# A change to a kernel

A Trainium2 kernel in raw Bass. Each change is traced through the code before it is run; then its result is given, and at the end why.

## The inputs

The reference program's inputs, by name, type and shape:

~~~text
x: float32 [16, 256, 128]
ctx_1024: float32 [16, 64, 128]
L0_xattn_Wq: float32 [128, 128]
L0_xattn_bq: float32 [128]
L0_xattn_Wk: float32 [128, 128]
L0_xattn_bk: float32 [128]
L0_xattn_Wv: float32 [128, 128]
L0_xattn_bv: float32 [128]
L0_xattn_Wo: float32 [128, 128]
L0_xattn_bo: float32 [128]
L0_ffn_Wr: float32 [128, 8]
L0_ffn_br: float32 [8]
L0_ffn_W1: float32 [8, 128, 512]
L0_ffn_b1: float32 [8, 512]
L0_ffn_W2: float32 [8, 512, 128]
L0_ffn_b2: float32 [8, 128]
~~~

## The kernel

This version passes the check below. Parts that the changes do not touch are left out, as marked.

~~~python
import numpy as np
import concourse.bass as bass
from concourse import mybir
from contextlib import ExitStack
F32 = mybir.dt.float32
F32R = mybir.dt.float32r
U32 = mybir.dt.uint32
ALU = mybir.AluOpType
ACT = mybir.ActivationFunctionType
AX_X = mybir.AxisListType.X
P = 128
HEADS = 16
SLOTS = 4
EPS = 1e-5
_WIDTHS = [("ident", P), ("wq_t", P), ("wk_t", P), ("wr", 8), ("bq_col", 1), ("bk_col", 1), ("head_mask", SLOTS),
           ("half_mask", 2), ("max_rows", 2), ("v_fill", 32), ("wv_t", P), ("wo_t", P),
           ("bv_rep", P), ("bo_row", P), ("br_row", 8)]
COL = {}
_at = 0
for _name, _w in _WIDTHS:
    COL[_name] = (_at, _at + _w)
    _at += _w
CONST_W = _at
FIRST_W = COL["wv_t"][0]
def xattn_moe_kernel(nc, x, ctx_t, consts, experts, out):
    B, TOK, D = x.shape
    KEYS = ctx_t.shape[2]
    QT = TOK // P
    HD = D // HEADS
    FC = 4
    F = FC * P
    NE = experts.shape[0]
    HALF = P // 2
    GROUPS = 4
    PAIRS = HEADS // 2
    SCALE = 1.0 / float(np.sqrt(np.float32(HD)))
    assert D == P and QT == 2 and 2 * KEYS == P and HD == 8 and SLOTS == 4 and B == 16
    with ExitStack() as ctx:
        def sb(name, shape, dt=F32):
            return ctx.enter_context(nc.sbuf_tensor(name, shape, dt))
        def psum(name):
            return ctx.enter_context(nc.psum_tensor(name, [P, 2, TOK], F32))
        def sem(name):
            return ctx.enter_context(nc.semaphore(name))
        QB = 3
# ... lines 46 to 48 left out
        minus_half = sb("minus_half", [P, QT])
        minus_one = sb("minus_one", [P, QT])
        eps_sb = sb("eps_sb", [P, QT])
        zeros = sb("zeros", [P, TOK])
        table_in = sb("table_in", [P, QT])
        stats1 = sb("stats1", [P, 2, QT, 6])
        mv1 = sb("mv1", [P, B, QT, 2])
        rstd1 = sb("rstd1", [P, B, QT, 1])
        ve1 = sb("ve1", [P, B, QT, 1])
        nm1 = sb("nm1", [P, B, QT, 1])
        shift1 = sb("shift1", [P, B, QT, 1])
        stats2 = sb("stats2", [P, 2, QT, 6])
        mv2 = sb("mv2", [P, 2, QT, 2])
        rstd2 = sb("rstd2", [P, 2, QT, 1])
        ve2 = sb("ve2", [P, 2, QT, 1])
        xn1 = sb("xn1", [P, B, QT, D])
        xn1_t = sb("xn1_t", [P, TOK])
        q_parts = sb("q_parts", [P, 2, 2, TOK], F32R)
        q_stack = sb("q_stack", [P, QB, SLOTS, TOK], F32R)
        k_parts = sb("k_parts", [P, 2, B * KEYS], F32R)
        k_stack = sb("k_stack", [P, SLOTS, B * KEYS])
        k_all = sb("k_all", [P, SLOTS, B * KEYS], F32R)
        k_diag = sb("k_diag", [P, SLOTS, B, 2, KEYS], F32R)
        v_all = sb("v_all", [P, B, PAIRS, 2 * HD, 2])
        negmax = sb("negmax", [P, 2, QT, HEADS])
        negmax_t = sb("negmax_t", [HEADS, 2, TOK], F32R)
        probs_t = sb("probs_t", [P, PAIRS, TOK])
        heads_sb = sb("heads_sb", [P, 2, TOK])
        numer = sb("numer", [P, 2, TOK])
        denom = sb("denom", [P, 2, TOK])
        inv_sum = sb("inv_sum", [P, TOK])
        attn_t = sb("attn_t", [P, TOK])
        bo_all = sb("bo_all", [P, D])
        x_bo = sb("x_bo", [P, 2, QT, D])
        x1 = sb("x1", [P, 4, QT, D])
        x1_b2 = sb("x1_b2", [P, 2, QT, D])
        xn2 = sb("xn2", [P, 2, QT, D])
        xn2_t = sb("xn2_t", [P, 3, TOK])
        tok_sum = sb("tok_sum", [P, 2])
        route = sb("route", [1, NE])
        route_top = sb("route_top", [1, 8])
        expert_id = sb("expert_id", [1, 2, 8], U32)
        EW = F + FC + F + D
        ew = sb("ew", [P, 3, EW])
        hid_t = sb("hid_t", [P, 2, FC, TOK])
        y_sb = sb("y_sb", [P, 2, QT, D])
        bank_a, bank_b, bank_c, bank_d, bank_e, bank_f, bank_g, bank_q = [psum(f"bank_{k}") for k in "abcdefgq"]
        MAX_BANK = [bank_a, bank_b, bank_c, bank_d]
        SCORE_BANK = [bank_e, bank_f, bank_a, bank_b]
        UP_BANK = [bank_c, bank_d]
        def const(name):
            a, b = COL[name]
            return cst[:, a:b]
        def const_col(name, k):
            a = COL[name][0] + k
            return cst[:, a:a + 1]
        def b1_of(par, c):
            return ew[:, par, F + c:F + c + 1]
        def w2_of(par, c):
            return ew[:, par, F + FC + c * D:F + FC + (c + 1) * D]
        def b2_of(par):
            return ew[:, par, F + FC + F:EW]
        def flat(bank):
            return bank.rearrange("p a t -> p (a t)")
        XLOADS = [0, 1, 2, 4, 10, B]
        PIECE = 4
        CLOADS = [0, 4, 8, B]
        STATS_AT = {-3: (0,), -2: (1,), 0: (2, 3), 1: (4, 5), 2: (6, 7), **{t: (t + 5,) for t in range(3, B - 5)}}
        SCALE_AT = {-3: ((0, 1),), -2: ((1, 2),), 0: ((2, 3),), 1: ((3, 4),), 2: ((4, 6),), 3: ((6, 8),),
                    **{t: ((t + 4, t + 5),) for t in range(4, B - 4)}}
        XN_AT = {1: (3,), 2: (4,), 3: (5,), 4: (6, 7), **{t: (t + 3,) for t in range(5, B - 3)}}
        LATE = 1
        ENDING = 2
        VLATE = 4
        FILLERS = {3: 2}
        RAMP = 5
        def late(n):
            return n < LATE
        def ending(n):
            return n >= ENDING
        ON_DVE = 2
        x_in = [sem(f"x_in{k}") for k in range(len(XLOADS) - 1)]
        cst_in = [sem(f"cst_in{k}") for k in range(2)]
        ctx_in = [sem(f"ctx_in{k}") for k in range(len(CLOADS) - 1)]
        kstack_in = [sem(f"kstack_in{k}") for k in range(3)]
        qstack_in = [sem(f"qstack_in{k}") for k in range(QB)]
        max_in = [sem(f"max_in{k}") for k in range(QB)]
        up_in = [sem(f"up_in{k}") for k in range(3)]
        down_in = [sem(f"down_in{k}") for k in range(3)]
        y_out = [sem(f"y_out{k}") for k in range(2)]
        numer_in = sem("numer_in")
        denom_in = sem("denom_in")
        qzero_done = sem("qzero_done")
        qzero_pool = sem("qzero_pool")
        klo_done = sem("klo_done")
        kall_dve = sem("kall_dve")
        kzero_dve = sem("kzero_dve")
        xn1_dve = sem("xn1_dve")
        bo_done = sem("bo_done")
        st1_raw = sem("st1_raw")
        st1_done = sem("st1_done")
        max_done = sem("max_done")
        qlo_done = sem("qlo_done")
        inv_done = sem("inv_done")
        x1_done = sem("x1_done")
        st2_raw = sem("st2_raw")
        st2_done = sem("st2_done")
        route_done = sem("route_done")
        top_done = sem("top_done")
        id_done = sem("id_done")
        y_done = sem("y_done")
        khi_done = sem("khi_done")
        kall_act = sem("kall_act")
        v_act = sem("v_act")
        xn1_act = sem("xn1_act")
        xn1t_done = sem("xn1t_done")
        qhi_done = sem("qhi_done")
        maxt_done = sem("maxt_done")
        hid_done = sem("hid_done")
        exp_done = sem("exp_done")
        heads_out = sem("heads_out")
        xn2t_done = sem("xn2t_done")
        k_proj = sem("k_proj")
        v_proj = sem("v_proj")
        bv_proj = sem("bv_proj")
        tr1_done = sem("tr1_done")
        q_proj = sem("q_proj")
        smax_done = sem("smax_done")
        tmax_done = sem("tmax_done")
        s_done = sem("s_done")
        pv_done = sem("pv_done")
        o_proj = sem("o_proj")
        tr2_done = sem("tr2_done")
        logit_done = sem("logit_done")
        up_done = sem("up_done")
        down_done = sem("down_done")
        zeros_set = sem("zeros_set")
        half_set = sem("half_set")
        kzero_pool = sem("kzero_pool")
        nm1_done = sem("nm1_done")
        shift1_done = sem("shift1_done")
        kdiag_done = sem("kdiag_done")
        vfill_done = sem("vfill_done")
        ve1_done = sem("ve1_done")
        rstd1_done = sem("rstd1_done")
        ve2_done = sem("ve2_done")
        rstd2_done = sem("rstd2_done")
        xn2_done = sem("xn2_done")
        xn2_dve = sem("xn2_dve")
        attn_done = sem("attn_done")
        xbo_done = sem("xbo_done")
        x1b2_done = sem("x1b2_done")
        STEPS = range(-3, B + 6)
        def maxt_bank(n):
            return bank_d if n < RAMP else bank_f
        LAST = B - 1
        def due(t, k):
            return [n for n in range(B) if n + k - (n == LAST and k >= 2) == t]
        def split2(n):
            return max(n + 1 - (B - 2), 0)
        def up_bank(n, half):
            return (bank_a, bank_b)[half] if n == LAST else UP_BANK[half]
        def down_bank(n):
            return bank_e if n == LAST else bank_g
        def live(n):
            return 0 <= n < B
        KGROUPS = [(0, PIECE), (PIECE, 2 * PIECE), (2 * PIECE, B)]
        def k_bank(g):
            return flat(bank_f) if g == 2 else bank_g[:, 1, :]
        def k_cols(g):
            return slice(KGROUPS[g][0] * KEYS, KGROUPS[g][1] * KEYS)
        def v_bank(c):
            return bank_g[:, c // 3, :]
        def cols_of(c):
            return slice(c * PIECE * KEYS, (c + 1) * PIECE * KEYS)
        block = ctx.enter_context(nc.Block())
        @block.sync
        def _(sp):
            def load_x(k):
                a, b = XLOADS[k], XLOADS[k + 1]
                sp.dma_start(x_sb[:, a:b], x[a:b].rearrange("b (p q) d -> p b q d", q=QT)).then_inc(x_in[k], 16)
# ... lines 230 to 233 left out
            def stack_k(g):
                cols = k_cols(g)
                if g == 0:
                    sp.wait_ge(kzero_dve, 1)
                else:
                    sp.wait_ge(kzero_pool, 1)
                sp.wait_ge(khi_done, g + 1)
                for row in range(2):
                    sp.dma_start(k_stack[row::4, :, cols], k_parts[:, 0, cols].bitcast(F32)
                                 ).then_inc(kstack_in[g], 16)
                sp.wait_ge(klo_done, g + 1)
                sp.dma_start(k_stack[2::4, :, cols], k_parts[:, 1, cols].bitcast(F32)).then_inc(kstack_in[g], 16)
            def stack_q_high(n):
                buf = n % QB
                sp.wait_ge(qhi_done, n + 1)
                if n <= 1:
                    sp.wait_ge(qzero_done, n + 1)
                if n == 2:
                    sp.wait_ge(qzero_pool, 1)
                if n >= QB:
                    sp.wait_ge(s_done, GROUPS * (n - QB + 1))
                for row in (0, 2):
                    sp.dma_start(q_stack[row::4, buf].bitcast(F32), q_parts[:, n % 2, 0, :].bitcast(F32)
                                 ).then_inc(qstack_in[buf], 16)
            def stack_q_low(n):
                buf = n % QB
                sp.wait_ge(qlo_done, n + 1)
                sp.dma_start(q_stack[1::4, buf].bitcast(F32), q_parts[:, n % 2, 1, :].bitcast(F32)
                             ).then_inc(qstack_in[buf], 16)
            def stack_max(n):
                buf = n % QB
                sp.wait_ge(maxt_done, n + 1)
                if n >= QB:
                    sp.wait_ge(s_done, GROUPS * (n - QB + 1))
                sp.dma_start(q_stack[3::32, buf].bitcast(F32), negmax_t[:, n % 2, :].bitcast(F32)
                             ).then_inc(max_in[buf], 16)
            def split_heads(n):
                sp.wait_ge(heads_out, n + 1)
                if n >= 2:
                    sp.wait_ge(inv_done, n - 1)
                sp.dma_start(denom[:, n % 2], heads_sb[1::2]).then_inc(denom_in, 16)
                if n >= 2:
                    sp.wait_ge(attn_done, n - 1)
                sp.dma_start(numer[:, n % 2], heads_sb[0::2]).then_inc(numer_in, 16)
            def load_expert(n):
                buf = n % 3
                sp.wait_ge(id_done, n + 1)
                if n >= 3:
                    sp.wait_ge(down_done, n - 2)
                    sp.wait_ge(x1b2_done, n - 2)
                e = sp.value_load(expert_id[0:1, n % 2, 0:1], min_val=0, max_val=NE - 1)
                for a, b, landed in ((0, F + FC, up_in), (F + FC, EW, down_in)):
                    sp.dma_start(ew[:, buf, a:b], experts[bass.ds(e, 1), :, a:b].rearrange("o p c -> p (o c)")
                                 ).then_inc(landed[buf], 16)
            def store_y(n):
                par = n % 2
                sp.wait_ge(y_done, n + 1)
                sp.dma_start(out[n:n + 1].rearrange("b (p q) d -> p (b q d)", q=QT),
                             y_sb[:, par].rearrange("p q d -> p (q d)")).then_inc(y_out[par], 16)
            for t in STEPS:
                for n in due(t, 6):
                    store_y(n)
                if live(t - 2) and t - 2 < LAST:
                    split_heads(t - 2)
                if live(t + 1) and t < RAMP:
                    stack_q_high(t + 1)
                for n in due(t, 4):
# ... lines 301 to 304 left out
                if live(t):
                    stack_max(t)
                if live(t + 1) and t >= RAMP:
                    stack_q_high(t + 1)
                if live(t + 1):
# ... lines 310 to 325 left out
        def _(pool):
# ... lines 327 to 331 left out
            def zero_q():
                nc.gpsimd.memset(q_stack[:, 2].bitcast(F32), 0.0).then_inc(qzero_pool, 1)
            def scale1(a, b):
                group = slice(a, b)
                def like(c):
                    return c[:].unsqueeze(1).unsqueeze(3).to_broadcast([P, b - a, QT, 1])
# ... lines 338 to 350 left out
            def norm2(n):
# ... lines 352 to 359 left out
                if n >= 2:
                    pool.wait_ge(tr2_done, n - 1)
                for q in range(1 if split2(n) else QT):
                    nc.gpsimd.tensor_scalar(xn2[:, par, q, :], x1[:, n % 4, q, :], mv2[:, par, q, 0:1],
                                            rstd2[:, par, q, :], ALU.subtract, ALU.mult).then_inc(xn2_done, 1)
            def diag_k(c, h):
                some = slice(PIECE * c, PIECE * (c + 1))
                pool.wait_ge(kstack_in[min(c, 2)], 16 * 3)
                nc.gpsimd.tensor_scalar(k_diag[:, :, some, h, :],
                                        k_stack[:, :, cols_of(c)].rearrange("p s (b k) -> p s b k", k=KEYS),
                                        const_col("half_mask", h), const_col("max_rows", h), ALU.mult, ALU.add
                                        ).then_inc(kdiag_done, 1)
            def fill_v(c):
                mine = v_all[:, PIECE * c:PIECE * (c + 1)].rearrange("p b c r k -> p (b c) (r k)")
                nc.gpsimd.tensor_copy(mine, const("v_fill").unsqueeze(1).to_broadcast([P, PIECE * PAIRS, 32])
                                      ).then_inc(vfill_done, 1)
            def add_bo(n):
                if n == 0:
                    pool.wait_ge(bo_done, 1)
                if n >= 2:
                    pool.wait_ge(x1_done, n - 1)
                nc.gpsimd.tensor_tensor(x_bo[:, n % 2], x_sb[:, n],
                                        bo_all[:].unsqueeze(1).to_broadcast([P, QT, D]), ALU.add
                                        ).then_inc(xbo_done, 1)
            def normalise_heads(n):
                pool.wait_ge(inv_done, n + 1)
                pool.wait_ge(numer_in, 16 * (n + 1))
                if n >= 1:
                    pool.wait_ge(o_proj, n)
                nc.gpsimd.tensor_tensor(attn_t[:], numer[:, n % 2], inv_sum[:], ALU.mult).then_inc(attn_done, 1)
            def add_b2(n):
                pool.wait_ge(down_in[n % 3], 16 * (n // 3 + 1))
                if n >= 2:
                    pool.wait_ge(y_done, n - 1)
                nc.gpsimd.tensor_tensor(x1_b2[:, n % 2], x1[:, n % 4], b2_of(n % 3).unsqueeze(1).to_broadcast([P, QT, D]),
                                        ALU.add).then_inc(x1b2_done, 1)
            pool.wait_ge(half_set, 3)
            for t in STEPS:
                if t == 0:
                    pool.wait_ge(xn1_dve, 2 * QT)
                    zero_q()
                    fill_v(0)
                    diag_k(0, 0)
                    diag_k(0, 1)
                if t == 1:
                    fill_v(1)
                if t == 2:
                    fill_v(2)
                    fill_v(3)
                if live(t - 3) and t - 3 < LAST:
                    normalise_heads(t - 3)
                for n in due(t, 5):
                    if RAMP < t < LAST + 2:
                        add_b2(n)
                for a, b in SCALE_AT.get(t, ()):
                    scale1(a, b)
                for n in due(t, 2):
                    add_bo(n)
                if live(t - 3) and t - 3 < LAST:
                    norm2(t - 3)
                for n in due(t, 5):
                    if t <= RAMP or t >= LAST + 2:
                        add_b2(n)
                if t == LAST + 2:
                    norm2(LAST)
                if t == 1:
                    diag_k(1, 0)
                    diag_k(1, 1)
                if t in (5, 6, 7, 8):
                    diag_k((t - 1) // 2, (t - 1) % 2)
        @block.scalar
        def _(act):
            act.dma_start(cst[:, 0:FIRST_W], consts[:, 0:FIRST_W]).then_inc(cst_in[0], 16)
            act.dma_start(cst[:, FIRST_W:], consts[:, FIRST_W:]).then_inc(cst_in[1], 16)
            for k in (1, 2):
                some = slice(CLOADS[k], CLOADS[k + 1])
                act.dma_start(ctx_sb[:, some], ctx_t[some].rearrange("b p k -> p b k")).then_inc(ctx_in[k], 16)
            act.wait_ge(half_set, 1)
            nc.scalar.activation(table_in[:], minus_half[:], ACT.Exp)
            def high_k(g):
                act.wait_ge(k_proj, g + 1)
                nc.scalar.activation(k_parts[:, 0, k_cols(g)], k_bank(g), ACT.Identity, bias=const("bk_col")
                                     ).then_inc(khi_done, 1)
            def place_k(c, slots):
                act.wait_ge(khi_done, min(c, 2) + 1)
                for m in slots:
                    nc.scalar.activation(k_all[:, m, cols_of(c)], k_parts[:, 0, cols_of(c)].bitcast(F32), ACT.Copy,
                                         scale=const_col("head_mask", m)).then_inc(kall_act, 1)
            def v_of(c):
                act.wait_ge(v_proj, max(c + 1, 4) if c >= 2 else c + 1)
                act.wait_ge(vfill_done, c + 1)
                for h in range(2):
                    rows = slice(HALF * h, HALF * (h + 1))
                    mine = v_all[rows, PIECE * c:PIECE * (c + 1)].rearrange("p b c r k -> p (b c) r k")
                    nc.scalar.copy(mine[:, :, HD * h:HD * (h + 1), 0],
                                   v_bank(c)[rows].rearrange("p (c d) -> p c d", d=HD)).then_inc(v_act, 1)
            def normalise_x(n):
                act.wait_ge(shift1_done, n + 1 - ON_DVE)
                for q in range(QT):
                    nc.scalar.activation(xn1[:, n, q, :], x_sb[:, n, q, :], ACT.Identity, bias=shift1[:, n, q, :],
                                         scale=rstd1[:, n, q, :]).then_inc(xn1_act, 1)
            def high_q(n):
                par = n % 2
                act.wait_ge(q_proj, n + 1)
                if n >= 2:
                    act.wait_ge(qstack_in[(n - 2) % QB], 48 * ((n - 2) // QB + 1))
                    act.wait_ge(smax_done, n - 1)
                nc.scalar.activation(q_parts[:, par, 0, :], bank_q[:, 1, :], ACT.Identity,
                                     bias=const("bq_col")).then_inc(qhi_done, 1)
            def exp_group(n, g):
                act.wait_ge(s_done, GROUPS * n + g + 1)
                if g == 0 and n >= 1:
                    act.wait_ge(pv_done, n)
                nc.scalar.activation(probs_t[:, 2 * g:2 * g + 2, :], SCORE_BANK[g][:], ACT.Exp,
                                     scale=SCALE).then_inc(exp_done, 1)
            def copy_heads(n):
                act.wait_ge(pv_done, n + 1)
                if n >= 1:
                    act.wait_ge(numer_in, 16 * n)
                    act.wait_ge(denom_in, 16 * n)
                nc.scalar.copy(heads_sb[:], bank_a[:] if n == LAST else bank_g[:]).then_inc(heads_out, 1)
            def xn2_transposed(n):
                par = n % 2
                act.wait_ge(tr2_done, n + 1)
                if n >= 2:
                    act.wait_ge(logit_done, n - 1)
                if n >= 3:
                    act.wait_ge(up_done, 2 * (n - 2))
                nc.scalar.activation(xn2_t[:, n % 3, :], bank_f[:, 0, :], ACT.Identity,
                                     accum_out=tok_sum[:, par:par + 1]).then_inc(xn2t_done, 1)
            def max_transposed(n):
                par = n % 2
                act.wait_ge(tmax_done, n + 1)
                if n >= 2:
                    act.wait_ge(max_in[(n - 2) % QB], 16 * ((n - 2) // QB + 1))
                nc.scalar.copy(negmax_t[:, par, :], maxt_bank(n)[0:HEADS, 0, :]).then_inc(maxt_done, 1)
            def xn1_transposed(n):
                act.wait_ge(tr1_done, n + 1)
                if n >= 1:
                    act.wait_ge(q_proj, n)
                nc.scalar.copy(xn1_t[:], bank_e[:, 0, :]).then_inc(xn1t_done, 1)
            def relu(n, half):
                if half == 0:
                    act.wait_ge(up_in[n % 3], 16 * (n // 3 + 1))
                    if n >= 2:
                        act.wait_ge(down_done, n - 1)
                for c in (2 * half, 2 * half + 1):
                    act.wait_ge(up_done, 2 * n + half + 1)
                    nc.scalar.activation(hid_t[:, n % 2, c, :], up_bank(n, half)[:, c % 2, :], ACT.Relu,
                                         bias=b1_of(n % 3, c)).then_inc(hid_done, 1)
            for t in STEPS:
                if t == -2:
                    high_k(0)
                    place_k(0, (3,))
                if live(t - 4) and not late(t - 4) and not ending(t - 4):
                    xn2_transposed(t - 4)
                if live(t - 2) and t - 2 != LAST:
                    copy_heads(t - 2)
                if live(t + 1) and t < RAMP:
                    xn1_transposed(t + 1)
                    high_q(t + 1)
                if t == 0:
                    high_k(1)
                if live(t - 4) and late(t - 4):
                    xn2_transposed(t - 4)
                if live(t - 1):
                    exp_group(t - 1, 0)
                    exp_group(t - 1, 1)
                if live(t) and t < RAMP:
                    max_transposed(t)
                if live(t - 1):
                    exp_group(t - 1, 2)
                    exp_group(t - 1, 3)
                if t == 0:
                    v_of(0)
                    normalise_x(2)
                    high_k(2)
                    place_k(1, range(SLOTS))
                if t == 1:
                    v_of(1)
                if t == VLATE:
                    v_of(2)
                    v_of(3)
                if live(t + 1) and t >= RAMP:
                    high_q(t + 1)
                if live(t) and t >= RAMP:
                    max_transposed(t)
                for n in due(t, 5):
                    relu(n, 0)
                    if t == LAST + 3:
                        xn2_transposed(LAST)
                    relu(n, 1)
                if t == LAST + 1:
                    copy_heads(LAST)
                for n in XN_AT.get(t, ()):
                    normalise_x(n)
                if live(t + 2) and t >= RAMP - 1:
                    xn1_transposed(t + 2)
                if t in (5, 6):
                    place_k(2, (2 * t - 10, 2 * t - 9))
                if t in (7, 8):
                    place_k(3, (2 * t - 14, 2 * t - 13))
                if live(t - 3) and ending(t - 3) and t - 3 < LAST:
                    xn2_transposed(t - 3)
        @block.tensor
        def _(pe):
            ident = const("ident")
            def keep_busy(bank, times):
                for _ in range(times):
                    nc.tensor.matmul(bank[:, 1, :], zeros[:, 0:P], zeros[:], start=True, stop=True)
            pe.wait_ge(zeros_set, 1)
            keep_busy(bank_f, 4)
            pe.wait_ge(cst_in[0], 16)
            def project_k(g):
                pe.wait_ge(ctx_in[g], 16)
                if g == 1:
                    pe.wait_ge(klo_done, 1)
                if g == 2:
                    pe.wait_ge(bo_done, 1)
                nc.tensor.matmul(k_bank(g), const("wk_t"), ctx_sb[:, KGROUPS[g][0]:KGROUPS[g][1]],
                                 start=True, stop=True).then_inc(k_proj, 1)
            def project_v(c):
                if c == 0:
                    pe.wait_ge(cst_in[1], 16)
                    pe.wait_ge(klo_done, 2)
                if c == 1:
                    pe.wait_ge(klo_done, 2)
                    pe.wait_ge(v_act, 2)
                if c == 2:
                    pe.wait_ge(heads_out, VLATE - 1)
                    pe.wait_ge(x1_done, VLATE - 2)
                for k in range(PIECE):
                    for h in range(2):
                        mm = nc.tensor.matmul(v_bank(c)[HALF * h:HALF * (h + 1), k * HALF:(k + 1) * HALF],
                                              ctx_sb[:, PIECE * c + k, :], const("wv_t")[:, HALF * h:HALF * (h + 1)],
                                              start=True, stop=True, tile_position=(0, HALF * h))
                mm.then_inc(v_proj, 1)
            def project_bv():
                pe.wait_ge(cst_in[1], 16)
                nc.tensor.matmul(bank_f[:, 0, 0:P], const("bv_rep"), const("wo_t"), start=True, stop=True
                                 ).then_inc(bv_proj, 1)
            def scores_for_max(n):
                par = n % 2
                pe.wait_ge(qhi_done, n + 1)
                pe.wait_ge(kall_dve, 1)
                pe.wait_ge(kall_act, 4 * (n // PIECE) + 1)
                if n >= 1:
                    pe.wait_ge(max_done, 4 * n)
                if 1 <= n <= RAMP:
                    pe.wait_ge(maxt_done, n)
                if n >= 2:
                    pe.wait_ge(exp_done, GROUPS * (n - 1))
                if n >= 6:
                    pe.wait_ge(hid_done, 4 * (n - 5))
                for q in range(QT):
                    for tile in range(4):
                        rows = slice(32 * tile, 32 * (tile + 1))
                        mm = nc.tensor.matmul(MAX_BANK[tile][:, q, :], q_parts[rows, par, 0, q * P:(q + 1) * P],
                                              k_all[rows, :, n * KEYS:(n + 1) * KEYS], start=True, stop=True,
                                              tile_position=(32 * tile, 0))
                mm.then_inc(smax_done, 1)
            def heads_product(n):
                if n == LAST:
                    bank = bank_a
                else:
                    bank = bank_g
                if live(n - 4) and n != LAST:
                    pe.wait_ge(y_done, n - 3)
                elif live(n - 2):
                    pe.wait_ge(x1_done, n - 1)
                if 1 <= n < LAST:
                    pe.wait_ge(heads_out, n)
                if n == 0:
                    pe.wait_ge(v_act, 4)
                if n == VLATE - 1:
                    pe.wait_ge(v_act, 8)
                pe.wait_ge(exp_done, GROUPS * (n + 1))
                for c in range(PAIRS):
                    tile, a = c % 4, c // 4
                    mm = nc.tensor.matmul(bank[32 * tile:32 * (tile + 1), a, :],
                                          v_all[:, n, c].rearrange("p r k -> p (r k)"), probs_t[:, c, :],
                                          start=True, stop=True, tile_position=(0, 32 * tile))
                mm.then_inc(pv_done, 1)
            def logits(n):
                par = n % 2
                pe.wait_ge(xn2t_done, n + 1)
                if late(n) and n + 4 < RAMP:
                    pe.wait_ge(qlo_done, n + 6)
                elif live(n + 4):
                    pe.wait_ge(qlo_done, n + 5)
                if n >= 1:
                    pe.wait_ge(route_done, n)
                nc.tensor.matmul(bank_q[0:1, 0, 0:NE], tok_sum[:, par:par + 1], const("wr"),
                                 start=True, stop=True).then_inc(logit_done, 1)
            def scores_t(n):
                buf = n % QB
                pe.wait_ge(qstack_in[buf], 48 * (n // QB + 1))
                pe.wait_ge(max_in[buf], 16 * (n // QB + 1))
                if n < 3 * PIECE:
                    pe.wait_ge(kdiag_done, 2 * (n // PIECE + 1))
                else:
                    pe.wait_ge(kdiag_done, 8)
                if n == 0:
                    pe.wait_ge(klo_done, 3)
                pe.wait_ge(xn1t_done, min(n + 3, B))
                for shalf in range(2):
                    if shalf == 0 and n >= 3:
                        pe.wait_ge(xn2t_done, n - 2)
                    if shalf == 1 and live(n + 1):
                        pe.wait_ge(max_done, 4 * (n + 1) + 2)
                    for low in range(2):
                        for i in range(2):
                            rows = slice(HALF * i, HALF * (i + 1))
                            slot = 2 * shalf + low
                            mm = nc.tensor.matmul(SCORE_BANK[2 * shalf + i][:, low, :],
                                                  k_diag[rows, slot, n].rearrange("p h k -> p (h k)"),
                                                  q_stack[rows, buf, slot, :], start=True, stop=True)
                            if low == 1:
                                mm.then_inc(s_done, 1)
            def project_o(n):
                pe.wait_ge(attn_done, n + 1)
                if n + 1 < LAST:
                    pe.wait_ge(heads_out, n + 2)
                elif n < LAST:
                    pe.wait_ge(y_done, n - 2)
                else:
                    pe.wait_ge(exp_done, GROUPS * B)
                bank = bank_b if n == LAST else bank_g
                for q in range(QT):
                    mm = nc.tensor.matmul(bank[:, 0, q * P:(q + 1) * P], attn_t[:, q * P:(q + 1) * P],
                                          const("wo_t"), start=True, stop=True)
                mm.then_inc(o_proj, 1)
            def project_q(n):
                pe.wait_ge(xn1t_done, n + 1)
                if n >= 1:
                    pe.wait_ge(qlo_done, n)
                if n <= RAMP:
                    if live(n - 6):
                        pe.wait_ge(route_done, n - 5)
                elif live(n - 5):
                    pe.wait_ge(route_done, n - 4)
                nc.tensor.matmul(bank_q[:, 1, :], const("wq_t"), xn1_t[:], start=True, stop=True
                                 ).then_inc(q_proj, 1)
            def transpose_max(n):
                par = n % 2
                pe.wait_ge(max_done, 4 * (n + 1))
                if n >= RAMP:
                    pe.wait_ge(exp_done, GROUPS * (n - 1) + 2)
                for q in range(QT):
                    mm = nc.tensor.transpose(maxt_bank(n)[0:HEADS, 0, q * P:(q + 1) * P], negmax[:, par, q, :], ident)
                mm.then_inc(tmax_done, 1)
            def up(n, half):
                if half == 0:
                    pe.wait_ge(up_in[n % 3], 16 * (n // 3 + 1))
                if live(n + 5):
                    pe.wait_ge(max_done, 4 * (n + 5) + 3 + half)
                elif n == LAST:
                    pe.wait_ge(heads_out, B)
                    pe.wait_ge(x1_done, B)
                else:
                    pe.wait_ge(hid_done, 4 * (n - 1) + 2 * half + 2)
                for c in (2 * half, 2 * half + 1):
                    mm = nc.tensor.matmul(up_bank(n, half)[:, c % 2, :], ew[:, n % 3, c * P:(c + 1) * P],
                                          xn2_t[:, n % 3, :], start=True, stop=True)
                mm.then_inc(up_done, 1)
            def transpose1(n):
                if n < ON_DVE:
                    pe.wait_ge(xn1_dve, QT * (n + 1))
                else:
                    pe.wait_ge(xn1_act, QT * (n + 1 - ON_DVE))
                if live(n - 3):
                    pe.wait_ge(exp_done, GROUPS * (n - 3) + 1)
                if n >= 1:
                    pe.wait_ge(xn1t_done, n)
                for q in range(QT):
                    mm = nc.tensor.transpose(bank_e[:, 0, q * P:(q + 1) * P], xn1[:, n, q, :], ident)
                mm.then_inc(tr1_done, 1)
            def down(n, half):
                if half == 0:
                    pe.wait_ge(down_in[n % 3], 16 * (n // 3 + 1))
                    if live(n + 2) and n + 2 < LAST:
                        pe.wait_ge(x1_done, n + 3)
                    elif n < LAST:
                        pe.wait_ge(x1_done, min(n + 3, LAST))
                        pe.wait_ge(y_done, n)
                pe.wait_ge(hid_done, 4 * n + 2 * half + 2)
                for c in (2 * half, 2 * half + 1):
                    for q in range(QT):
                        mm = nc.tensor.matmul(down_bank(n)[:, 0, q * P:(q + 1) * P],
                                              hid_t[:, n % 2, c, q * P:(q + 1) * P],
                                              w2_of(n % 3, c), start=(c == 0 and q == 0), stop=(c == FC - 1),
                                              skip_group_check=True)
                if half == 1:
                    mm.then_inc(down_done, 1)
            def transpose2(n):
                par = n % 2
                pe.wait_ge(xn2_done, QT * (n + 1) - split2(n))
                if split2(n):
                    pe.wait_ge(xn2_dve, split2(n))
                if live(n + 3) and n + 3 >= RAMP:
                    pe.wait_ge(maxt_done, n + 4)
                elif live(n + 2):
                    pe.wait_ge(exp_done, GROUPS * (n + 2) + 2)
                else:
                    pe.wait_ge(xn2t_done, n)
                for q in range(QT):
                    mm = nc.tensor.transpose(bank_f[:, 0, q * P:(q + 1) * P], xn2[:, par, q, :], ident)
                mm.then_inc(tr2_done, 1)
            for t in STEPS:
                if t == -2:
                    project_k(0)
                    keep_busy(bank_f, 2)
                if live(t):
                    scores_for_max(t)
                if live(t - 4) and not late(t - 4) and not ending(t - 4):
                    transpose2(t - 4)
                if live(t - 2) and t - 2 != LAST:
                    heads_product(t - 2)
                if live(t + 1) and t < RAMP:
                    transpose1(t + 1)
                    project_q(t + 1)
                if t == -1:
                    project_bv()
                if t == 0:
                    project_k(1)
                if t == 3:
                    project_o(0)
                if live(t - 4) and late(t - 4):
                    transpose2(t - 4)
                if live(t - 4) and not late(t - 4) and t - 4 < LAST:
                    logits(t - 4)
                if live(t - 1):
                    scores_t(t - 1)
                if live(t) and t < RAMP:
                    transpose_max(t)
                if t == 0:
                    project_v(0)
                    project_k(2)
                if t == 1:
                    project_v(1)
                if live(t - 3) and 0 < t - 3 < LAST:
                    project_o(t - 3)
                if t == VLATE:
                    project_v(2)
                    project_v(3)
                if t in FILLERS:
                    keep_busy(bank_c, FILLERS[t])
                if live(t - 4) and late(t - 4):
                    logits(t - 4)
                if live(t + 1) and t >= RAMP:
                    project_q(t + 1)
                if live(t) and t >= RAMP:
                    transpose_max(t)
                for n in due(t, 5):
                    up(n, 0)
                    up(n, 1)
                if t == LAST + 2:
                    project_o(LAST)
                if t == LAST + 3:
                    transpose2(LAST)
                    logits(LAST)
                if t == LAST + 1:
                    heads_product(LAST)
                if live(t + 2) and t >= RAMP - 1:
                    transpose1(t + 2)
                for n in due(t, 5):
                    down(n, 0)
                    down(n, 1)
                if live(t - 3) and ending(t - 3) and t - 3 < LAST:
                    transpose2(t - 3)
        @block.vector
        def _(dve):
            nc.vector.memset(k_stack[:, :, 0:4 * KEYS], 0.0).then_inc(kzero_dve, 1)
            nc.vector.memset(q_stack[:, 0].bitcast(F32), 0.0).then_inc(qzero_done, 1)
            def low_k(g):
                dve.wait_ge(khi_done, g + 1)
                nc.vector.scalar_tensor_tensor(
                    out=k_parts[:, 1, k_cols(g)], in0=k_bank(g), scalar=const("bk_col"),
                    in1=k_parts[:, 0, k_cols(g)].bitcast(F32), op0=ALU.add, op1=ALU.subtract).then_inc(klo_done, 1)
            def place_k():
                dve.wait_ge(khi_done, 1)
                for m in range(3):
                    st = nc.vector.tensor_scalar(k_all[:, m, cols_of(0)], k_parts[:, 0, cols_of(0)].bitcast(F32),
                                                 const_col("head_mask", m), None, ALU.mult)
                st.then_inc(kall_dve, 1)
            def add_bias_rows():
                dve.wait_ge(bv_proj, 1)
                nc.vector.tensor_tensor(bo_all[:], bank_f[:, 0, 0:P], const("bo_row"), ALU.add).then_inc(bo_done, 1)
            def normalise_x(n):
                dve.wait_ge(rstd1_done, n + 1)
                for q in range(QT):
                    nc.vector.tensor_scalar(xn1[:, n, q, :], x_sb[:, n, q, :], mv1[:, n, q, 0:1],
                                            rstd1[:, n, q, :], ALU.subtract, ALU.mult).then_inc(xn1_dve, 1)
            def add_y(n):
                par = n % 2
                dve.wait_ge(down_done, n + 1)
                dve.wait_ge(x1b2_done, n + 1)
                if n >= 2:
                    dve.wait_ge(y_out[par], 16 * (n // 2))
                nc.vector.tensor_tensor(y_sb[:, par], down_bank(n)[:, 0, :].rearrange("p (q d) -> p q d", q=QT),
                                        x1_b2[:, par], ALU.add).then_inc(y_done, 1)
            def reduce_max(n, tiles):
                par = n % 2
                if tiles[0] == 0:
                    dve.wait_ge(smax_done, n + 1)
                    if n >= 2:
                        dve.wait_ge(tmax_done, n - 1)
                for tile in tiles:
                    nc.vector.tensor_reduce(negmax[:, par, :, SLOTS * tile:SLOTS * (tile + 1)],
                                            MAX_BANK[tile][:].rearrange("p q (s k) -> p q s k", k=KEYS),
                                            AX_X, ALU.max, negate=True).then_inc(max_done, 1)
            def route_logits(n):
                dve.wait_ge(logit_done, n + 1)
                if n >= 1:
                    dve.wait_ge(id_done, n)
                nc.vector.scalar_tensor_tensor(out=route[:], in0=bank_q[0:1, 0, 0:NE], scalar=1.0 / TOK,
                                               in1=const("br_row")[0:1], op0=ALU.mult, op1=ALU.add
                                               ).then_inc(route_done, 1)
            def route_best(n):
                dve.wait_ge(route_done, n + 1)
                nc.vector.max(route_top[:], route[:]).then_inc(top_done, 1)
                dve.wait_ge(top_done, n + 1)
                if n >= 2:
                    dve.wait_ge(up_in[(n - 2) % 3], 16 * ((n - 2) // 3 + 1))
                nc.vector.max_index(expert_id[:, n % 2, :], route_top[:], route[:]).then_inc(id_done, 1)
            def add_x1(n):
                par = n % 2
                dve.wait_ge(o_proj, n + 1)
                dve.wait_ge(xbo_done, n + 1)
                if n >= 4:
                    dve.wait_ge(x1b2_done, n - 3)
                bank = bank_b if n == LAST else bank_g
                nc.vector.tensor_tensor(x1[:, n % 4], bank[:, 0, :].rearrange("p (q d) -> p q d", q=QT),
                                        x_bo[:, par], ALU.add).then_inc(x1_done, 1)
            def stats2_of(n):
                par = n % 2
                dve.wait_ge(x1_done, n + 1)
                for q in range(QT):
                    st = nc.vector.bn_stats(stats2[:, par, q, :], x1[:, n % 4, q, :])
                st.then_inc(st2_raw, 1)
                dve.wait_ge(st2_raw, n + 1)
                if n >= 2:
                    dve.wait_ge(xn2_done, QT * (n - 1))
                for q in range(QT):
                    st = nc.vector.bn_aggr(mv2[:, par, q, :], stats2[:, par, q, :])
                st.then_inc(st2_done, 1)
            def stats1_of(n):
                par = n % 2
                for k, first in enumerate(XLOADS[:-1]):
                    if n == first:
                        dve.wait_ge(x_in[k], 16)
                for q in range(QT):
                    st = nc.vector.bn_stats(stats1[:, par, q, :], x_sb[:, n, q, :])
                st.then_inc(st1_raw, 1)
                dve.wait_ge(st1_raw, n + 1)
                for q in range(QT):
                    st = nc.vector.bn_aggr(mv1[:, n, q, :], stats1[:, par, q, :])
                st.then_inc(st1_done, 1)
            def low_q(n):
                par = n % 2
                dve.wait_ge(qhi_done, n + 1)
                if n >= 2:
                    dve.wait_ge(qstack_in[(n - 2) % QB], 48 * ((n - 2) // QB + 1))
                nc.vector.scalar_tensor_tensor(
                    out=q_parts[:, par, 1, :], in0=bank_q[:, 1, :], scalar=const("bq_col"),
                    in1=q_parts[:, par, 0, :].bitcast(F32), op0=ALU.add, op1=ALU.subtract
                ).then_inc(qlo_done, 1)
            def invert_sums(n):
                dve.wait_ge(denom_in, 16 * (n + 1))
                if n >= 1:
                    dve.wait_ge(attn_done, n)
                nc.vector.reciprocal(inv_sum[:], denom[:, n % 2]).then_inc(inv_done, 1)
            def normalise_heads(n):
                dve.wait_ge(inv_done, n + 1)
                dve.wait_ge(numer_in, 16 * (n + 1))
                dve.wait_ge(o_proj, n)
                nc.vector.tensor_tensor(attn_t[:], numer[:, n % 2], inv_sum[:], ALU.mult).then_inc(attn_done, 1)
            def norm2_second(n):
                par = n % 2
                dve.wait_ge(rstd2_done, n + 1)
                dve.wait_ge(tr2_done, n - 1)
                nc.vector.tensor_scalar(xn2[:, par, 1, :], x1[:, n % 4, 1, :], mv2[:, par, 1, 0:1],
                                        rstd2[:, par, 1, :], ALU.subtract, ALU.mult).then_inc(xn2_dve, 1)
            for t in STEPS:
# ... lines 944 to 962 left out
                if t == LAST + 3:
                    route_logits(LAST)
                    route_best(LAST)
                if live(t + 1) and 0 <= t < RAMP:
                    low_q(t + 1)
                if t == 0:
# ... lines 969 to 980 left out
                if live(t - 4) and late(t - 4):
                    route_logits(t - 4)
                    route_best(t - 4)
                if live(t + 1) and t >= RAMP:
                    low_q(t + 1)
                for n in STATS_AT.get(t, ()):
# ... lines 987 to 993 left out
_ARGS = ["x", "ctx_t", "consts", "experts"]
def kernel(**inputs):
# ... lines 996 to 999 left out
    B, TOK, D = x.shape
    KEYS = ctx.shape[1]
    W1, W2 = a["L0_ffn_W1"], a["L0_ffn_W2"]
    NE, _, F = W1.shape
    HD = D // HEADS
# ... lines 1005 to 1039 left out
    for name in _ARGS:
        v = np.ascontiguousarray(arrays[name])
        in_map[f"in_{name}"] = v
        args.append(nc.dram_tensor(f"in_{name}", v.shape, mybir.dt.from_np(v.dtype), kind="ExternalInput").ap())
    args.append(nc.dram_tensor("out_y", x.shape, F32, kind="ExternalOutput").ap())
# ... lines 1045 to 1048 left out
~~~

## The check

Each version is built for the chip and then run in the instruction-level simulator with its race detector on. The run must end, and the outputs must be finite and agree with the reference within bounds. A version can fail by a data race, a semaphore race, a deadlock, NaN or inf, wrong values, a read of memory that it has not written, or a refusal by the build. The simulator fills memory that was never written with NaN and refuses most reads of bytes that still belong to an earlier tile. The race detector takes semaphore waits and drains, with what follows from them, as order. Queue order serves between TensorE's matmuls and transposes, except in the row-tile case below; on another engine it does not order a compute instruction's write after an earlier compute instruction's read, whatever the distance. It also counts as data races, when nothing orders them, two engines on one PSUM bank and 32-partition quadrant, reads included; two matmuls from different row tiles of one tiling mode into one bank and quadrant; and two Pool instructions in which different Q7 cores both read or both write the same 16 partitions, the cores being counted from each operand's start partition. A wait on an engine's compute instruction covers its earlier compute instructions. Most reads of SBUF or PSUM bytes last written under another tensor's name are refused, padding included.

## Change 1, to the kernel above

~~~diff
--- before.py
+++ after.py
@@ -119,8 +119,8 @@
         XN_AT = {1: (3,), 2: (4,), 3: (5,), 4: (6, 7), **{t: (t + 3,) for t in range(5, B - 3)}}
         LATE = 1
         ENDING = 2
-        VLATE = 4
-        FILLERS = {3: 2}
+        V_AT = {1: 1, 2: 2, 3: 3}
+        FILLERS = {1: 2, 2: 1, 3: 1, 4: 2}
         RAMP = 5
         def late(n):
             return n < LATE
@@ -446,7 +446,7 @@
                     nc.scalar.activation(k_all[:, m, cols_of(c)], k_parts[:, 0, cols_of(c)].bitcast(F32), ACT.Copy,
                                          scale=const_col("head_mask", m)).then_inc(kall_act, 1)
             def v_of(c):
-                act.wait_ge(v_proj, max(c + 1, 4) if c >= 2 else c + 1)
+                act.wait_ge(v_proj, c + 1)
                 act.wait_ge(vfill_done, c + 1)
                 for h in range(2):
                     rows = slice(HALF * h, HALF * (h + 1))
@@ -535,11 +535,8 @@
                     normalise_x(2)
                     high_k(2)
                     place_k(1, range(SLOTS))
-                if t == 1:
-                    v_of(1)
-                if t == VLATE:
-                    v_of(2)
-                    v_of(3)
+                if t in V_AT:
+                    v_of(V_AT[t])
                 if live(t + 1) and t >= RAMP:
                     high_q(t + 1)
                 if live(t) and t >= RAMP:
@@ -585,9 +582,10 @@
                 if c == 1:
                     pe.wait_ge(klo_done, 2)
                     pe.wait_ge(v_act, 2)
-                if c == 2:
-                    pe.wait_ge(heads_out, VLATE - 1)
-                    pe.wait_ge(x1_done, VLATE - 2)
+                if c >= 2:
+                    pe.wait_ge(heads_out, c - 1)
+                if c == 3:
+                    pe.wait_ge(x1_done, 1)
                 for k in range(PIECE):
                     for h in range(2):
                         mm = nc.tensor.matmul(v_bank(c)[HALF * h:HALF * (h + 1), k * HALF:(k + 1) * HALF],
@@ -631,8 +629,8 @@
                     pe.wait_ge(heads_out, n)
                 if n == 0:
                     pe.wait_ge(v_act, 4)
-                if n == VLATE - 1:
-                    pe.wait_ge(v_act, 8)
+                if n in (1, 2):
+                    pe.wait_ge(v_act, 4 + 2 * n)
                 pe.wait_ge(exp_done, GROUPS * (n + 1))
                 for c in range(PAIRS):
                     tile, a = c % 4, c // 4
@@ -775,8 +773,12 @@
                     transpose2(t - 4)
                 if live(t - 2) and t - 2 != LAST:
                     heads_product(t - 2)
+                if t == 0:
+                    keep_busy(bank_e, 1)
                 if live(t + 1) and t < RAMP:
                     transpose1(t + 1)
+                    if 2 <= t < RAMP - 1:
+                        keep_busy(bank_f, 1)
                     project_q(t + 1)
                 if t == -1:
                     project_bv()
@@ -790,18 +792,17 @@
                     logits(t - 4)
                 if live(t - 1):
                     scores_t(t - 1)
+                if t == 0:
+                    keep_busy(bank_e, 2)
                 if live(t) and t < RAMP:
                     transpose_max(t)
                 if t == 0:
                     project_v(0)
                     project_k(2)
-                if t == 1:
-                    project_v(1)
+                if t in V_AT:
+                    project_v(V_AT[t])
                 if live(t - 3) and 0 < t - 3 < LAST:
                     project_o(t - 3)
-                if t == VLATE:
-                    project_v(2)
-                    project_v(3)
                 if t in FILLERS:
                     keep_busy(bank_c, FILLERS[t])
                 if live(t - 4) and late(t - 4):
~~~

### Trace

1. The diff, hunk by hunk.
 - Constants: `VLATE` goes, `V_AT = {1: 1, 2: 2, 3: 3}` comes, and `FILLERS` becomes `{1: 2, 2: 1, 3: 1, 4: 2}`.
 - ACT `v_of`: the wait becomes `v_proj >= c + 1`.
 - ACT loop: `v_of(1)`, `v_of(2)`, `v_of(3)` run at t=1, 2, 3 (bank_g, v_all, v_act).
 - PE `project_v`: c>=2 waits `heads_out >= c - 1`, and c=3 also waits `x1_done >= 1`.
 - PE `heads_product`: n=1 waits v_act 6, n=2 waits v_act 8, and the wait at n=3 goes.
 - PE loop, early: `keep_busy(bank_e, 1)` at t=0, and `keep_busy(bank_f, 1)` at t=2, 3 between `transpose1` and `project_q`.
 - PE loop, later: `keep_busy(bank_e, 2)` at t=0, `project_v` by V_AT, and bank_c fillers at t=1..4.

2. Geometry. `psum(name)` is `[P, 2, TOK]` fp32 with TOK=256, so each tensor is 2 KiB per partition, one bank. A write to `[:, 1, :]` therefore conflicts with any other engine on `[:, 0, :]`. `v_bank(c)` is `bank_g[:, 0, :]` for c=0, 1, 2 and `bank_g[:, 1, :]` for c=3. Four pieces of 64 columns fill 256.

3. bank_g at t=2. `heads_product(0)` waits `v_act >= 4`, so both copies of v_of(0) and v_of(1) have read the bank. It raises pv_done to 1, and ACT's `copy_heads(0)` at the head of its t=2 raises heads_out to 1. `project_v(2)` waits `heads_out >= 1`. Could a DVE read of bank_g be open? project_o(0) is not issued before t=3, and the low_k reads ended with klo_done 2, awaited by `project_v(0)`. ACT `v_of(2)` waits v_proj 3, which only the last matmul of project_v(2) supplies.

4. bank_g at t=3. `heads_product(1)` waits heads_out 1 and v_act 6. Each v_of adds 2, so 6 means v_of(2) is finished, and overwriting columns of v_bank(2) is ordered. Then `project_o(0)` waits `heads_out >= 2` and writes half 0. DVE `add_x1(0)` reads it after o_proj 1 and raises x1_done to 1. `project_v(3)` waits heads_out 2 and `x1_done >= 1`, so neither reader is still in the bank when half 1 is written.

5. bank_g at t=4 and t=5. `heads_product(2)` has live(0), so it waits x1_done 1, heads_out 2 and v_act 8. The last means v_of(3) has left the bank. `project_o(1)` follows behind heads_out 3. `heads_product(3)` waits x1_done 2 and heads_out 3 on its own lines, so the old x1_done 2 wait inside project_v(2) is not missed. Its lost `v_act >= 8` was already met by n=2 on the same queue.

6. v_all. Is chunk 2 filled before v_of(2) at t=2? Pool issues `fill_v(2)` and `fill_v(3)` at the start of its t=2, and v_of waits `vfill_done >= c + 1`, 3 and 4. heads_product first reads chunk 2 at n=8, long after v_act 8. The operand `ctx_sb[:, 8..15]` landed under ctx_in[2], awaited by `project_k(2)` at t=0. `wv_t` is covered by cst_in[1].

7. Can the earlier waits close a cycle? At t=2 PE needs heads_out 1, which ACT gives before its own v_of(2). ACT then waits for v_proj 3 after exp_group(1, 3), whose scores PE issued before project_v(2). Pool reaches fill_v(2) through scale1 (partly left out) and diag_k(1), the latter fed by kstack_in[1]; the printed part waits on nothing from v_of(2).
 At t=3 PE waits x1_done 1. That needs o_proj 1 (already issued), attn_done 1 (Pool t=3) and xbo_done 1 (Pool t=2). The step in which DVE calls add_x1(0) is left out. The old code waited x1_done 2 at the same place of t=4, after transpose_max(4) and before scores_for_max(5); that fits add_x1(t-3) running in step t without needing the next scores. The wait at t=3 has the same shape one step earlier. After project_v(3), PE's remaining work at t=3 is fillers without semaphores.

8. v_proj count. The old `max(c + 1, 4)` made v_of(2) wait for both projections. Now 3 names project_v(2) exactly and 4 names project_v(3). They are no longer adjacent, and each is the only source of its increment.

9. `keep_busy(bank_e, 1)` at t=0, before `transpose1(1)`. ACT reads bank_e in xn1_transposed(0). `project_q(0)` at t=-1 already waited `xn1t_done >= 1`, so that read is over. No score has been written there yet.

10. `keep_busy(bank_e, 2)` at t=0, after the scores slot. xn1_transposed(1) reads bank_e; `project_q(1)`, earlier in t=0, waited `xn1t_done >= 2`. The next ACT read is after transpose1(2), whose tr1_done is later in the PE queue. Half 1 holds nothing live, since scores_t(0) at t=1 rewrites both halves with `start=True`.

11. `keep_busy(bank_f, 1)` at t=2. Readers of bank_f so far: add_bias_rows (bo_done awaited by project_k(2)), high_k(2) and low_k(2) (klo_done 3 awaited by scores_t(0), and low_k itself waits khi_done 3), and exp_group(0, 1). The last ends before exp_done 4, which `scores_for_max(2)` awaits. At t=3 `scores_for_max(3)` awaits exp_done 8, past exp_group(1, 1). maxt_bank is bank_d below RAMP, and transpose2(0) first uses bank_f at t=4, where this filler does not run (`t < RAMP - 1`).

12. Does the bank_f filler disturb later data, or race with scores_t across row tiles? scores_t(1) writes bank_f from rows 64-127, a 64-row tile, while the filler is a full-array matmul. These are not two row tiles of one mode, and the filler occupies those rows too. The check's rule names different row tiles of one tiling mode. The Trainium skill's PSUM page likewise reports its measured collision between TensorE writes for such tiles, and its TensorE page has matmuls completing in program order. The bank_c filler at t=3 followed by the row-tiled scores_for_max(4) is the same relation. All writes use `start=True`, so cleared bits harm no open group; down's accumulation in bank_g or bank_e starts after t=4.

13. bank_c fillers at t=1..4. Each follows `transpose_max(t)`, which waits `max_done >= 4 * (t + 1)`: 8, 12, 16, 20. So reduce_max has left bank_c. `up(0, 0)` first uses it at t=5. The following scores_for_max overwrites both q halves that are read. At t=4 the filler still precedes logits(0), which uses bank_q.

14. `zeros[:, 0:P]` and `zeros[:]` are covered by zeros_set, and the shapes (128x128, 128x256) are legal. No printed line still uses VLATE.

15. Forecast. The riskiest new access is project_v(3) into bank_g between add_x1(0) and heads_product(2). It is closed by `pe.wait_ge(x1_done, 1)` in front and `pe.wait_ge(v_act, 4 + 2 * n)` behind. The remaining doubt is a deadlock through the unseen place of add_x1(0). No printed line shows a fault, so a pass is expected.

Verdict before the run: it passes the check (chance of passing: 90 in 100).

### Result

The version passed the check.

## Why change 1 passed

A near version failed with a data race:

~~~text
PsumBankConflict: PSUM bank conflict (core 0): DVE READ(bank_g) and the earlier PE WRITE(bank_g) both use PSUM bank 6, partitions 0-31, and nothing orders them: the earlier instruction is PE instruction #146 and engine DVE is only synchronized with PE instructions through #129.
Prior Instruction I-1961 :  PE Matmult out=[dt.float32@bank_g_set+448:[[512, 64], [1, 64]]] in=[dt.float32@cst_set+434:[[954, 128], [1, 64]], dt.float32@ctx_sb_set+960:[[1024, 128], [1, 64]]] start_tensor_calc=True stop_tensor_calc=True tile_size=(128, 64) tile_position=(0, 0) 
[cut]
~~~

From that version to this one:

~~~diff
--- before.py
+++ after.py
@@ -585,4 +585,6 @@
                 if c >= 2:
                     pe.wait_ge(heads_out, c - 1)
+                if c == 3:
+                    pe.wait_ge(x1_done, 1)
                 for k in range(PIECE):
                     for h in range(2):
~~~

The tightest place is bank_g at t=3. `project_o(0)` writes half 0, DVE's `add_x1(0)` reads it, and `project_v(3)` then writes half 1 of the same 2 KiB bank. `heads_out >= 2` covers ACT's `copy_heads(1)`, not DVE's `add_x1(0)`. The read is closed by `pe.wait_ge(x1_done, 1)`, because `add_x1(0)` makes the first increment of x1_done. Behind it, `v_act >= 8` in `heads_product(2)` keeps the next write off ACT's reads in `v_of(3)`.

The near version differs by that wait alone. Its message names a PE write at `bank_g_set+448` from `ctx_sb_set+960`: 448 = 256 + 3*64 and 960 = 15*64. That is the last piece of `project_v(3)`. The other access is a DVE read of bank_g; the message is cut before it names the instruction. It is `add_x1(0)`: the added wait covers DVE only up to that instruction's increment, and the earlier DVE reads of bank_g, in `low_k(0)` and `low_k(1)`, were already behind `klo_done >= 2`. DVE knows PE only through #129, while the write is #146.

The deciding rule is the check's: two engines on one bank and quadrant must be ordered, whichever columns they touch. The Trainium skill's PSUM page says the same of the chip. The old kernel was protected by `x1_done >= VLATE - 2`, that is 2, in front of both late projections.

The trace in hindsight. The forecast was right. Step 4 decided it: it found `add_x1(0)` as the DVE reader and closed it with `x1_done >= 1`; step 2 had already set out that a half-bank write conflicts with the other half. Step 7 leaned on a guess about where the unprinted DVE loop calls `add_x1(0)`; the pass settles that no deadlock arises there. It also settles in the checker the doubt of step 12, a full-array filler next to 64-row score matmuls in bank_f. For the chip that rests on the PSUM page's wording about row tiles of one mode.

To carry over. When a TensorE write into a shared PSUM bank is moved earlier, list each engine still reading any column of that bank at the new place, and find the wait that covers each one separately.
